# A change to a kernel

A Trainium2 kernel in raw Bass. Each change is traced through the code before it is run; then its result is given, and at the end why.

## The inputs

The reference program's inputs, by name, type and shape:

~~~text
x: float32 [16, 64, 128]
ctx_1024: float32 [16, 1601, 128]
mask_BxS2_bk0: bool [16, 1601]
L0_xattn_Wq: float32 [128, 1024]
L0_xattn_Wkv: float32 [128, 2048]
L0_xattn_Wo: float32 [1024, 128]
L0_xattn_ln1_w: float32 [128]
L0_xattn_ln1_b: float32 [128]
L0_xattn_ln2_w: float32 [128]
L0_xattn_ln2_b: float32 [128]
L0_attn_norm_w: float32 [128]
L0_attn_norm_b: float32 [128]
L0_attn_W_in: float32 [128, 256]
L0_attn_W_gate: float32 [128, 256]
L0_attn_W_dt: float32 [256, 256]
L0_attn_b_dt: float32 [256]
L0_attn_W_B: float32 [256, 16]
L0_attn_W_C: float32 [256, 16]
L0_attn_A_log: float32 [256, 16]
L0_attn_W_out: float32 [256, 128]
L0_ffn_g1: float32 [128]
L0_ffn_g2: float32 [128]
L0_ffn_Wq: float32 [128, 128]
L0_ffn_Wkc: float32 [32, 128]
L0_ffn_Wvc: float32 [32, 128]
L0_ffn_Wo: float32 [128, 128]
L0_ffn_Wr: float32 [8, 128]
L0_ffn_expert_bias: float32 [8]
L0_ffn_sW1: float32 [128, 128]
L0_ffn_sW2: float32 [128, 128]
L0_ffn_sW3: float32 [128, 128]
L0_ffn_eW1: float32 [8, 128, 128]
L0_ffn_eW2: float32 [8, 128, 128]
L0_ffn_eW3: float32 [8, 128, 128]
L1_xattn_g1: float32 [128]
L1_xattn_b1: float32 [128]
L1_xattn_g2: float32 [128]
L1_xattn_b2: float32 [128]
L1_xattn_Wq: float32 [128, 1024]
L1_xattn_Wkv: float32 [128, 2048]
L1_xattn_Wout: float32 [1024, 128]
L1_attn_in_proj_w: float32 [512, 128]
L1_attn_conv_w: float32 [256, 1, 4]
L1_attn_conv_b: float32 [256]
L1_attn_A_log: float32 [4]
L1_attn_dt_w: float32 [4, 256]
L1_attn_dt_b: float32 [4]
L1_attn_B_w: float32 [256, 256]
L1_attn_C_w: float32 [256, 256]
L1_attn_D: float32 [4]
L1_attn_ln_w: float32 [256]
L1_attn_ln_b: float32 [256]
L1_attn_out_proj_w: float32 [128, 256]
L1_ffn_w_gate: float32 [352, 128]
L1_ffn_w_up: float32 [352, 128]
L1_ffn_w_down: float32 [128, 352]
~~~

## The kernel

This version passes the check below. Parts that the changes do not touch are left out, as marked.

~~~python
from contextlib import ExitStack
import numpy as np
import concourse.bass as bass
from concourse import mybir
F32 = mybir.dt.float32
F16 = mybir.dt.float16
BF16 = mybir.dt.bfloat16
U8 = mybir.dt.uint8
U32 = mybir.dt.uint32
I32 = mybir.dt.int32
ALU = mybir.AluOpType
ACT = mybir.ActivationFunctionType
AX = mybir.AxisListType
P = 128
B, L, D = 16, 64, 128
TOK = B * L
NT = TOK // P
PAIRS = B // 2
S = 1601
CT = S // P
TAIL = S - CT * P
KT = CT + 1
H, DH = 16, 64
INNER = H * DH
HL = H * L
HALF = HL // 2
STEPS = 2 * (KT + 1)
# ... lines 28 to 35 left out
LN_EPS = 1e-5
RMS_EPS = 1e-6
class Steps:
    def __init__(self, eng, sem, base=0):
        self.eng, self.sem, self.base, self.n = eng, sem, base, 0
    def mark(self, ins):
        self.n += 1
        return ins.then_inc(self.sem, 1)
    def wait(self):
        self.eng.wait_ge(self.sem, self.base + self.n)
    def link(self, ins):
        self.mark(ins)
# ... lines 48 to 54 stand in the diff
        return v.tensor_scalar(t.bitcast(I32), val.bitcast(I32), 1, None, ALU.logical_shift_right)
    if k == 1:
        return v.tensor_scalar(out.bitcast(I32), t.bitcast(I32), -1.0, float(0x5F3759DF), ALU.mult, ALU.add)
    if k in (2, 6):
        return v.tensor_tensor(t, out, out, ALU.mult)
    if k == 3:
        return v.tensor_tensor(t, t, val, ALU.mult)
    if k == 4:
        return v.scalar_tensor_tensor(t, t, -10.0 / 3.0, t, ALU.add, ALU.mult)
    if k == 5:
        return v.scalar_tensor_tensor(out, t, 5.0, out, ALU.add, ALU.mult)
    if k == 7:
        return v.scalar_tensor_tensor(t, t, -0.5 * CUBE ** 3, val, ALU.mult, ALU.mult)
    return v.scalar_tensor_tensor(out, t, 1.5 * CUBE, out, ALU.add, ALU.mult)
def rsqrt(v, steps, out, val, t):
    for k in range(RSQRT_STEPS):
# ... lines 71 to 88 left out
def cross_attention(nc, glob, name, ctx_dram, mask_dram, w_dram):
    masked = mask_dram is not None
    ident, fold, xres = glob["ident"], glob["fold"], glob["xres"]
    with ExitStack() as st:
        def sb(n, shape, dt=F32):
            return st.enter_context(nc.sbuf_tensor(f"{name}_{n}", shape, dt))
        def sem(n):
            return glob["sem"](f"{name}_{n}")
        psum = st.enter_context(nc.psum_tensor(f"{name}_psum", [P, 8, 512], F32))
        lnT_hi, lnT_lo = sb("lnT_hi", [P, TOK], F16), sb("lnT_lo", [P, TOK], F16)
        latT_hi, latT_lo = sb("latT_hi", [P, TOK], F16), sb("latT_lo", [P, TOK], F16)
        lat_hi, lat_lo = sb("lat_hi", [P, NT, D], F16), sb("lat_lo", [P, NT, D], F16)
        qk_hi, qk_lo = ([sb(f"qk_{part}{s}", [P, H, D], F16) for s in range(2)] for part in ("hi", "lo"))
        vo_c, vo_l = sb("vo_c", [P, H, D + 1]), sb("vo_l", [P, H, D + 1])
        vec = sb("vec", [P, 4])
        w1, b1, w2, b2 = (vec[:, k:k + 1] for k in range(4))
        x_both = [sb(f"x_both{k}", [P, 2, KT, D], F16) for k in range(2)]
        xT_both = [sb(f"xT_both{k}", [P, 2, KT * P], F16) for k in range(2)]
# ... lines 107 to 113 stand in the diff
        raw_in = [sem(f"raw_in{k}") for k in range(2)]
        prep_ready, prep_act, prep_dve = sem("prep_ready"), sem("prep_act"), sem("prep_dve")
        fold_ready, lat_ready, dve_steps = sem("fold_ready"), sem("lat_ready"), sem("dve_steps")
        latT_hi_ready, lat16_ready, prep_done = sem("latT_hi_ready"), sem("lat16_ready"), sem("prep_done")
        qk_hi_ready, qk_lo_ready, lnT_ready, lnT_hi_ready, latT_lo_ready = (
            sem(n) for n in ("qk_hi_ready", "qk_lo_ready", "lnT_ready", "lnT_hi_ready", "latT_lo_ready"))
        x_kept = [sem(f"x_kept{k}") for k in range(2)]
# ... lines 121 to 125 left out
        def load_raw(sp, n, par, i):
            src = ctx_dram[bass.ds(n, 1), :, :].rearrange("o s d -> (o s) d")
            sp.dma_start(raw[par][:, 0:CT, :], src[0:CT * P, :].rearrange("(p j) d -> p j d", j=CT)).then_inc(raw_in[par], 16)
            sp.dma_start(raw[par][0:TAIL, CT, :], src[CT * P:S, :]).then_inc(raw_in[par], 16)
            sp.dma_start(raw[par][TAIL:P, CT, :], src[S - P:S - TAIL, :]).then_inc(raw_in[par], 16)
# ... lines 131 to 140 left out
        def load_xT_rest(sp, n, par):
            turned_part(sp, n, par, 0, FRONT, KT).then_inc(xT_back[par], 16)
            turned_part(sp, n, par, 1, 0, KT).then_inc(xT_low[par], 16)
# ... lines 144 to 152 left out
        def halves(pool, n):
# ... lines 154 to 156 left out
            pool.tensor_copy(x16[:, 0, :, :], xt[:, :, :]).then_inc(x_hi_ready, 1)
            wait_alone(pool, x_hi_ready, n + 1)
            pool.tensor_tensor(x16[:, 1, :, :], xt[:, :, :], x16[:, 0, :, :], ALU.subtract).then_inc(x16_ready, 1)
        x_step = [None]
        def context_stats(v, wait, n, par, i, part):
            if part == 0:
                x_step[0] = Steps(v, norm_steps, n * NORM_STEPS)
                v.wait_ge(raw_in[par], (i + 1) * 48)
            steps = x_step[0]
            if part < 4:
                for j in range(4 * part, min(4 * part + 4, KT)):
                    steps.mark(v.bn_stats(xstats[:, j, :], raw[par][:, j, :]))
            elif part == 4:
# ... lines 170 to 181 stand in the diff
        def context_normal(pool, wait, n, par):
            if not (isinstance(n, int) and n == 0):
# ... lines 184 to 190 stand in the diff
            eng.wait_ge(sem, value)
        with ExitStack() as pre:
            def tmp(n, shape, dt=F32):
                return pre.enter_context(nc.sbuf_tensor(f"{name}_{n}", shape, dt))
            Wq, Wkv = tmp("Wq", [P, INNER]), tmp("Wkv", [P, 2 * INNER])
            Wo = tmp("Wo", [P, H // 2, D])
# ... lines 197 to 239 left out
            with nc.Block() as block:
# ... lines 241 to 310 left out
                def _(act):
                    for n in range(N_PREP):
                        if n in by_act:
                            act.wait_ge(prep_ready, n + 1)
                            out, src = copy_of(n, by_act[n])
                            act.activation(out, src, ACT.Copy).then_inc(prep_act, 1)
                        elif n == LATX:
                            act.wait_ge(prep_ready, n + 1)
                            act.activation(latT_hi[:, :], slot_of(n), ACT.Copy).then_inc(latT_hi_ready, 1)
                            act.wait_ge(lnT_ready, 1)
                            act.activation(lnT_hi[:, :], lnT[:, :], ACT.Copy).then_inc(lnT_hi_ready, 1)
                        elif n in halved:
                            act.wait_ge(prep_ready, n + 1)
                            k = halved[n] - 1
                            act.activation(heads_of(qk_hi[k // 2], 8 * (k % 2)), by_heads(n), ACT.Copy).then_inc(qk_hi_ready, 1)
                @block.gpsimd
                def _(pool):
                    if not masked:
                        pool.memset(xt[:, :, D - 1:D], 1.0).then_inc(ones_ready, 1)
# ... lines 330 to 336 left out
                    pool.tensor_tensor(lat_lo[:, :, :], latx[:, :, :], lat_hi[:, :, :], ALU.subtract).then_inc(lat16_ready, 1)
                @block.vector
                def _(v):
                    steps = Steps(v, dve_steps)
                    for t in range(NT):
                        steps.mark(v.bn_stats(stats[:, t, :], xres[:, t, :]))
                    steps.wait()
                    for t in range(NT):
                        steps.mark(v.bn_aggr(mv[:, t, :], stats[:, t, :]))
                    v.wait_ge(vec_in, 16 * 4)
                    for f, w, b in ((F1, w1, b1), (F2, w2, b2)):
                        steps.link(v.tensor_scalar(f[:, :], fold[:, :], w, None, ALU.mult))
                        ins = steps.mark(v.tensor_copy(f[:, D - 1:D], b))
                    steps.wait()
                    v.tensor_copy(vo_c[:, :, D:D + 1], ident[:, D - 1:D].unsqueeze(1).to_broadcast([P, H, 1]))
                    v.tensor_copy(vo_l[:, :, D:D + 1], ident[:, D - 1:D].unsqueeze(1).to_broadcast([P, H, 1])).then_inc(fold_ready, 1)
                    twice_normal(v, steps, mv, roots, rt, rv, LN_EPS)
                    for t in range(NT):
                        steps.mark(v.tensor_scalar(lat[:, t, :], xres[:, t, :], mv[:, t, 0:1], r2[:, t:t + 1], ALU.subtract, ALU.mult))
                    steps.wait()
                    v.tensor_copy(latx[:, :, 0:D - 1], lat[:, :, 0:D - 1]).then_inc(lat_ready, 1)
                    v.memset(latx[:, :, D - 1:D], 1.0).then_inc(lat_ready, 1)
                    for n in range(N_PREP):
# ... lines 360 to 363 left out
                        elif n == LAT:
                            v.wait_ge(prep_ready, n + 1)
                            v.tensor_scalar(lnT[:, :], slot_of(n), w2, b2, ALU.mult, ALU.add).then_inc(lnT_ready, 1)
                        elif n == LATX:
                            v.wait_ge(latT_hi_ready, 1)
                            v.tensor_tensor(latT_lo[:, :], slot_of(n), latT_hi[:, :], ALU.subtract).then_inc(latT_lo_ready, 1)
                            v.wait_ge(lnT_hi_ready, 1)
                            v.tensor_tensor(lnT_lo[:, :], lnT[:, :], lnT_hi[:, :], ALU.subtract).then_inc(prep_done, 1)
                        elif n in halved:
                            k = halved[n] - 1
                            v.wait_ge(qk_hi_ready, k + 1)
                            v.tensor_tensor(heads_of(qk_lo[k // 2], 8 * (k % 2)), by_heads(n), heads_of(qk_hi[k // 2], 8 * (k % 2)),
                                            ALU.subtract).then_inc(qk_lo_ready, 1)
# ... lines 377 to 379 left out
def twice_normal(v, steps, mv, roots, rt, rv, eps2):
    var = mv[:, :, 1:2].rearrange("p t o -> p (t o)")
    steps.mark(v.tensor_scalar(rv[:, 1, :], var, 1.0 + eps2, LN_EPS * eps2, ALU.mult, ALU.add))
    steps.link(v.tensor_scalar(rv[:, 0, :], var, LN_EPS, None, ALU.add))
    rsqrt(v, steps, *(x[:, :, :].rearrange("p k t -> p (k t)") for x in (roots, rv, rt)))
def attention_loop(nc, glob, name, st, sb, sem, psum, held, mask_dram, context_stats, context_normal):
# ... lines 386 to 389 left out
    KW = KT * P
    NC_ = HL // P
    TAIL2 = TAIL + TAIL % 2
    MAXW = CT * P + TAIL2 + L
# ... lines 394 to 407 left out
    sum_c, sum_l = sb("sum_c", [P, H, 2, L]), sb("sum_l", [P, H, 2, L])
# ... lines 409 to 413 left out
    if masked:
        mrow = [sb(f"mrow{k}", [P, S], U8) for k in range(2)]
        mcol = [sb(f"mcol{k}", [P, KT], U8) for k in range(2)]
        brow = sb("brow", [P, MAXW], BF16)
        bcol = [sb(f"bcol{k}", [P, KT]) for k in range(2)]
# ... lines 419 to 424 left out
    aux_ready, aux_free, hi_ready = sem("aux_ready"), sem("aux_free"), sem("hi_ready")
    later_q_used = sem("later_q_used")
    m_ready, const_in, shift_ready, shift_in = sem("m_ready"), sem("const_in"), sem("shift_ready"), sem("shift_in")
    s_ready, p32_ready, p_hi_ready, p_lo_ready, pv_done = (
        sem("s_ready"), sem("p32_ready"), sem("p_hi_ready"), sem("p_lo_ready"), sem("pv_done"))
    sum_out = sem("sum_out")
    score = [psum[:, k, :] for k in range(RING)]
    acc = [psum[:, 4 + k, :] for k in range(2)]
    aux = psum[:, 6:8, :].rearrange("p a b -> p (a b)")
# ... lines 434 to 436 left out
    LAST = STEPS - 1
# ... lines 438 to 448 left out
    def items(par, first, last, pre=False):
# ... lines 450 to 456 left out
        if not pre and par == 0 and not first:
# ... lines 458 to 468 left out
    def base_items(i, par, first, lat=1):
        outs = 0 if first else OUT_ITEMS
# ... lines 471 to 474 left out
    class At:
        def __init__(self, i, par, first, last, near):
            self.i, self.par, self.first, self.last = i, par, first, last
            self.b = i * 2 + par
            self.half = i * (2 * STEPS) + par * STEPS
            self.n, self.npar, self.ni = self.b + 1, 1 - par, i + par
            self.items = items(par, first, last)
            self.base = base_items(i, par, first)
# ... lines 483 to 486 left out
        def place(self, item):
            return aux
        def before(self, item, bank):
            return self.free(item, bank) - 2
        def ready(self, item, bank=1):
            return 2 * (base_items(self.i, self.par, self.first, 0) + self.index[item]) + 1 + bank
# ... lines 493 to 508 left out
    def every(eng, before, body):
        before(Pre())
        def pair(i, first, last, near=False):
            for par in range(2):
                body(At(i, par, first, last, near))
# ... lines 514 to 523 left out
    def queries_part(a, bank, aux, q, k):
        src = aux[:, 512 * bank:512 * bank + 512].rearrange("p (c h k l) -> p c h k l", h=2, k=2, l=L)[:, :, :, k, :]
        c = (a % 2) * (NC_ // 2) + bank * (NC_ // 4)
        if k == 0:
            dst = q[a // 2][0][:, c:c + NC_ // 4, :].rearrange("p c (h l) -> p c h l", l=L)
        else:
            dst = q[:, (a // 2) * HL + c * P:(a // 2) * HL + (c + NC_ // 4) * P].rearrange("p (c h l) -> p c h l", h=2, l=L)
        return dst, src
    def later_part(s, q, half):
        c = slice(half * NC_ // 2, (half + 1) * NC_ // 2)
# ... lines 534 to 540 left out
    def add_heads(eng, steps):
        n = H
        while n > 1:
            n //= 2
            steps.link(eng.tensor_tensor(prod[:, 0:n, :], prod[:, 0:n, :], prod[:, n:2 * n, :], ALU.add))
    with nc.Block() as block:
        @block.sync
        def _(sp):
            def load_mask(n, par):
# ... lines 550 to 552 left out
                sp.dma_start(mcol[par][0:TAIL, CT:KT], one[CT * P:S].rearrange("(p o) -> p o", o=1)).then_inc(mask_in[par], 16)
            def row_of(q):
                return q[P - 1:P, :, :]
            def rows(at):
                if at.npar == 0:
                    sp.wait_ge(aux_free, at.free(("q", Q_ITEMS - 1)))
# ... lines 559 to 575 left out
            def body(at):
# ... lines 577 to 584 left out
                if at.has_next2:
                    if not masked:
                        store_x(sp, at.b + 2)
                    wait_alone(sp, s_ready, at.half + 2 * FRONT)
                    sp.wait_ge(held["prep_done"], 1)
                    load_xT_front(sp, at.b + 2, at.par)
                    wait_alone(sp, s_ready, at.half + 2 * KT)
                    sp.wait_ge(held["prep_done"], 1)
                    load_xT_rest(sp, at.b + 2, at.par)
                    wait_alone(sp, pv_done, at.half + 2 * KT)
# ... lines 595 to 598 left out
        def _(pe):
            def scores(u, par, half, b, i):
# ... lines 601 to 604 left out
                if u == 2 * KT and par == 0:
                    pe.wait_ge(pair_ready, i + 1)
                s = 1 if j == KT else 0
                k_hi, k_lo = (latTp[0][:, :], latTp[1][:, :]) if s else (
                    xT_hi[par][:, j * P:(j + 1) * P], xT_lo[par][:, j * P:(j + 1) * P])
                if not (isinstance(half, int) and half + u < RING):
                    pe.wait_ge(p_lo_ready, half + u - RING + 1)
# ... lines 612 to 615 left out
            def products(u, at):
                j, r = u // 2, u % RING
                pe.wait_ge(p_lo_ready, at.half + u + 1)
                if j == KT:
                    rows = slice(L * at.par, L * at.par + L)
                    out, v_hi, v_lo, start, stop = aux[:, (u % 2) * HALF:(u % 2) * HALF + HALF], latp[0][rows, :], latp[1][rows, :], True, True
# ... lines 622 to 625 left out
                if u == 0:
                    pe.wait_ge(x_kept[at.par], (at.i + 1) * 16)
                    if not (at.first and at.par == 0):
                        pe.wait_ge(sum_out, at.b)
                pe.matmul(out, v_hi, p_hi[r][rows, :], start=start, stop=False)
                pe.matmul(out, v_hi, p_lo[r][rows, :], start=False, stop=False)
                pe.matmul(out, v_lo, p_hi[r][rows, :], start=False, stop=stop).then_inc(pv_done, 1)
            def outputs(a, at):
                for j, h in enumerate(out_heads(a)):
                    pe.matmul(out_place(j, at), sum_c[:, h, :, :].rearrange("p a l -> p (a l)"), vo_c[:, h, :], start=True, stop=False)
                    ins = pe.matmul(out_place(j, at), sum_l[:, h, :, :].rearrange("p a l -> p (a l)"), vo_l[:, h, :], start=False, stop=True)
                return ins
            def aux_item(at, item):
                kind, a = item
                aux = at.place(item)
                def free(bank):
                    n = at.before(item, bank)
                    if n is not None:
                        pe.wait_ge(aux_free, n)
                if kind == "q":
                    for bank in range(2):
                        free(bank)
                        for k in range(H // 4):
                            h = (a % 2) * (H // 2) + bank * (H // 4) + k
                            out, s, pair = aux[:, 512 * bank + k * P:512 * bank + (k + 1) * P], a // 2, bass.ds(at.n * L, 2 * L)
# ... lines 651 to 655 left out
                if kind == "max":
# ... lines 657 to 665 left out
                    for bank in range(2):
# ... lines 667 to 669 left out
                        ins = pe.matmul(aux[:, 512 * bank:512 * bank + w], lhs, xT_hi[at.npar][:, k:k + w], start=True, stop=True)
                        if a % 2 == 1 and bank == 1:
                            ins = pe.matmul(aux[:, 512 + w:512 + w + L], q_hi[1][at.npar][:, a // 2, :],
                                            latT_hi[:, bass.ds(at.n * L, L)], start=True, stop=True)
# ... lines 674 to 676 left out
                if kind == "turn":
                    if isinstance(at, Pre):
                        keep_clock(pe, aux[:, 512:1024], ident, 14)
                    pe.wait_ge(m_ready, at.n + 1)
                    ins = pe.transpose(aux[0:NC_, 0:P], m8[:, :], ident[:, :])
                elif kind == "out":
                    ins = outputs(a, aux)
# ... lines 684 to 690 left out
            def body(at):
                for u in range(STEPS):
                    if u + AHEAD < STEPS:
                        scores(u + AHEAD, at.par, at.half, at.b, at.i)
                    elif at.has_next and u > LAST - AHEAD + HOLD:
                        k = u + AHEAD - STEPS
                        for k in range(0 if k == HOLD else k, k + 1):
                            scores(k, at.npar, at.half + STEPS, at.n, at.ni)
                    todo = [x for x in at.items.get(u, []) if x[0] != "lat"]
                    if len(todo) > 1:
                        aux_item(at, todo.pop(0))
                    if u == LAST - 1:
                        pe.wait_ge(aux_free, at.free(("lat", 0)) - 2)
                    products(u, at)
                    for item in todo:
                        aux_item(at, item)
            every(pe, before, body)
            k = base_items(PAIRS, 0, False) - EVEN_ITEMS
            pe.wait_ge(aux_free, 2 * k)
            for a in range(OUT_ITEMS):
                outputs(a, last_place(a)).then_inc(aux_ready, 2)
        @block.scalar
        def _(act):
            def parts(at, item):
                kind, a = item
                if kind != "q":
                    return
                if a == 0 and not isinstance(at, Pre):
                    act.wait_ge(later_q_used, LATER_PARTS * (at.i + 1))
                    if not at.first:
                        act.wait_ge(sum_steps, at.i * SUM_STEPS)
                for bank in range(2):
                    act.wait_ge(aux_ready, at.ready(item, bank))
                    later, src = queries_part(a, bank, at.place(item), later_q, 1)
                    act.activation(later, src, ACT.Copy, scale=Q_UNIT)
                    high, src = queries_part(a, bank, at.place(item), q_hi, 0)
                    act.activation(high, src, ACT.Copy, scale=Q_UNIT).then_inc(hi_ready, 1)
            def probabilities(u, at):
                j, r = u // 2, u % RING
                rows = slice(L * at.par, L * at.par + L) if j == KT else slice(0, P if j < CT else TAIL)
                bias = {"bias": bcol[at.par][rows, j:j + 1]} if masked and j < KT else {}
                if masked and u == 0:
                    act.wait_ge(bcol_ready, at.b + 1)
                act.wait_ge(s_ready, at.half + u + 1)
                if not (at.first and at.par == 0 and u < RING):
# ... lines 736 to 752 stand in the diff
                for k in range(2):
# ... lines 754 to 760 stand in the diff
                return pool.tensor_tensor(lo, whole, hi, ALU.subtract)
            def later_high(at):
                wait_alone(pool, hi_ready, at.n * HI_PARTS)
                if not at.first:
                    wait_alone(pool, s_ready, at.half)
                for half in range(2):
                    for s in range(2):
                        dst, src = later_part(s, q_hi, half)
                        pool.tensor_copy(dst, src).then_inc(hi_ready, 2)
            def later_low(at):
                for half in range(2):
                    for s in range(2):
                        wait_alone(pool, hi_ready, at.n * HI_PARTS + half * 4 + 2 * (s + 1))
                        lo, whole = later_part(s, q_lo, half)
                        hi, _ = later_part(s, q_hi, half)
                        low(whole, lo, hi).then_inc(later_q_used, 1)
            add_mask = dict(scalar1=-1.0, scalar2=BIG, op0=ALU.add, op1=ALU.mult)
# ... lines 778 to 785 left out
            def mask_col(n, par, i, exps=None):
# ... lines 787 to 791 left out
                pool.tensor_scalar(bcol[par][0:TAIL, CT:KT], mcol[par][0:TAIL, CT:KT], **add_mask).then_inc(bcol_ready, 1)
# ... lines 793 to 797 left out
            def outputs(pair, free):
                steps = Steps(pool, sum_steps, pair * SUM_STEPS)
                pool.wait_ge(aux_free, free)
# ... lines 801 to 803 left out
                steps.mark(pool.tensor_tensor(tile, tile, prod[:, 0:1, :], ALU.add))
# ... lines 805 to 816 left out
            def body(at):
                if at.has_next:
                    if masked:
                        mask_col(at.n, at.npar, at.ni, None if at.first and at.par == 0 else at.half - 2)
# ... lines 821 to 823 left out
                if at.par == 0 and not at.first:
                    wait_alone(pool, pv_done, at.half)
# ... lines 826 to 832 left out
                if at.par == 0 and not at.first:
# ... lines 834 to 836 left out
        def _(v):
# ... lines 838 to 842 left out
            def consume(at, item):
                kind, a = item
                aux = at.place(item)
                if kind == "q":
                    for bank in range(2):
                        v.wait_ge(hi_ready, at.n * HI_PARTS + 2 * a + bank + 1)
                        (hi, src), (lo, _) = (queries_part(a, bank, aux, q, 0) for q in (q_hi, q_lo))
                        v.scalar_tensor_tensor(lo, src, Q_UNIT, hi, ALU.mult, ALU.subtract).then_inc(aux_free, 1)
                if kind == "max":
# ... lines 852 to 854 left out
                    for bank in range(2):
                        w0 = MAX0 * (a % 2) + 512 * bank
                        w = min(512, (MAX0, MAXW)[a % 2] - w0)
                        src, m = aux[:, 512 * bank:512 * bank + w], mx[:, c, 2 * (a % 2) + bank:2 * (a % 2) + bank + 1]
                        if masked:
                            if isinstance(at, Pre):
                                v.wait_ge(aux_free, at.free(item, bank) - 2)
                            wait_alone(v, aux_ready, at.ready(item, bank))
                            ins = v.tensor_tensor_reduce(junk[:, 512 * bank:512 * bank + w], src, brow[:, w0:w0 + w], 1.0, -3.4e38, ALU.add, ALU.max, m)
# ... lines 864 to 866 left out
                        ins.then_inc(aux_free, 1)
                    if a == 2 * NC_ - 3:
                        v.wait_ge(const_in, (at.n + 1) * 16)
                        v.tensor_tensor(shift[:, :, :], const_rows[:, :, 0, :], const_rows[:, :, 1, :],
                                        ALU.add).then_inc(const_ready, 1)
                    if a == 2 * NC_ - 1:
                        v.wait_ge(aux_free, at.free(item))
                        v.tensor_reduce(m8[:, :], mx[:, :, :], AX.X, ALU.max).then_inc(m_ready, 1)
                elif kind == "turn":
                    v.wait_ge(aux_ready, at.ready(item))
                    v.wait_ge(const_ready, at.n + 1)
                    if not (isinstance(at.n, int) and at.n == 0):
                        v.wait_ge(shift_in, at.n * 16)
                    turned = aux[0:NC_, 0:P].unsqueeze(1).to_broadcast([NC_, 2, P])
                    v.tensor_tensor(shift_rows[:, :, 0, :], shift[:, :, :], turned, ALU.subtract)
# ... lines 882 to 887 stand in the diff
                if a == 0 and used is not None:
                    v.wait_ge(later_q_used, used)
                if a == 0 and not (isinstance(pair, int) and pair == 0):
                    v.wait_ge(sum_steps, pair * SUM_STEPS)
                heads = out_heads(a)
                for g in range(0, len(heads), 3):
                    hs = heads[g:g + 3]
                    src = at[:, 512 * (g // 3):512 * (g // 3) + (D + 1) * len(hs)].rearrange("p (h d) -> p h d", d=D + 1)
                    steps.mark(v.reciprocal(rec[:, hs[0]:hs[0] + len(hs)], src[:, :, D]))
                steps.wait()
# ... lines 898 to 902 left out
                ins.then_inc(aux_free, 2)
            def before(at):
                for item in at.index:
                    consume(at, item)
                    if item == ("q", Q_ITEMS - 1) and not masked:
                        for part in range(4, STATS_PARTS):
                            context_stats(v, wait_alone, 1, 1, 0, part)
            def body(at):
                for u in range(STEPS):
                    j, r = u // 2, u % RING
# ... lines 913 to 918 stand in the diff
                    for item in at.items.get(u - LAG, []):
                        if item[0] == "out":
                            project(item[1], aux, at.ready(item), at.i - 1, LATER_PARTS * (at.i + 1))
                        else:
                            consume(at, item)
# ... lines 924 to 929 stand in the diff
            v.wait_ge(aux_free, 2 * (k + OUT_ITEMS))
            steps = Steps(v, out_steps, PAIRS * OUT_STEPS)
            add_heads(v, steps)
            tile = xres[:, PAIRS - 1:PAIRS, :]
            steps.mark(v.tensor_tensor(tile, tile, prod[:, 0:1, :], ALU.add))
def normal_stats(v, steps, src, stats, mv):
    for t in range(src.shape[1]):
        steps.mark(v.bn_stats(stats[:, t, :], src[:, t, :]))
    steps.wait()
    for t in range(src.shape[1]):
        steps.mark(v.bn_aggr(mv[:, t, :], stats[:, t, :]))
    steps.wait()
def selective_scan(nc, glob, w):
# ... lines 943 to 948 left out
    with ExitStack() as st:
        def sb(n, shape, dt=F32):
            return st.enter_context(nc.sbuf_tensor(f"{name}_{n}", shape, dt))
        def sem(n):
            return glob["sem"](f"{name}_{n}")
        psum = st.enter_context(nc.psum_tensor(f"{name}_psum", [P, 8, 512], F32))
# ... lines 955 to 986 left out
        def half(c):
            return slice(c * CW, (c + 1) * CW)
        class Of:
            def __init__(self, s):
                self.i, self.s, self.q, self.first = s // 2, s, s % 2, s == 0
# ... lines 992 to 1001 left out
        with nc.Block() as block:
# ... lines 1003 to 1026 left out
            def _(pool):
                pool.wait_ge(norm_ready, 2)
                pool.tensor_tensor(xres[:, :, :], xres[:, :, :], u[:, :, :], ALU.add).then_inc(res_ready, 1)
# ... lines 1030 to 1043 left out
            def _(pe):
                def product(dst, parts, made):
                    for c in range(HALVES):
                        for n, (a, b) in enumerate(parts):
                            ins = pe.matmul(dst[:, half(c)], a, b[:, half(c)], start=n == 0, stop=n == len(parts) - 1)
# ... lines 1049 to 1074 left out
                def rows(o):
                    if o.first:
# ... lines 1077 to 1082 left out
                def sums(s, q, start, stop):
                    for k in range(KH):
                        pe.wait_ge(read_ready, s * KH + k + 1)
                        for c in range(HALVES):
                            ins = pe.matmul(y[k][:, half(c)], ident[:, :], read[q][k][:, half(c)], start=start, stop=stop)
# ... lines 1088 to 1109 left out
            def _(act):
                act.activation(pick[:, :, :], ident[0:2 * N, 0:N].unsqueeze(2).to_broadcast([2 * N, N, P]), ACT.Copy).then_inc(pick_ready, 1)
                act.wait_ge(in_turned, 1)
                act.activation(W_inT[:, :], slot[2][:, 0:DI], ACT.Copy).then_inc(inT_ready, 1)
# ... lines 1114 to 1116 left out
                act.activation(W_fold[:, :], slot[3][:, 0:WIDE], ACT.Copy).then_inc(fold_ready, 1)
# ... lines 1118 to 1124 left out
                act.activation(bc[:, :], slot[3][0:2 * N, :], ACT.Copy).then_inc(bc_ready, 1)
# ... lines 1126 to 1130 left out
                def body(o):
                    for k in range(KH):
                        if o.first:
                            act.wait_ge(dt_ready, k + 1)
                        for c in range(HALVES):
                            if not (o.first and k == 0):
                                act.wait_ge(state_ready, o.states(k, c - 1))
                            act.activation(decay[c], dt[k][:, half(c)], ACT.Exp, scale=A[:, k, o.s:o.s + 1]).then_inc(decay_ready, 1)
                    if o.first:
                        for k in range(KH):
                            act.wait_ge(gate_made, k + 1)
                            act.activation(gate[k][:, :], slot[k], ACT.Copy).then_inc(gate_copied, 1)
# ... lines 1143 to 1147 left out
            def _(v):
                steps = Steps(v, steps_v)
                normal_stats(v, steps, xres, stats, mv)
                twice_normal(v, steps, mv, roots, rt, rv, LN_EPS)
                for x, r in ((xn, r2), (u, r1)):
                    for t in range(NT):
                        ins = v.tensor_scalar(x[:, t, :], xres[:, t, :], mv[:, t, 0:1], r[:, t:t + 1], ALU.subtract, ALU.mult)
# ... lines 1155 to 1159 left out
                for k in range(KH):
# ... lines 1161 to 1165 left out
                    v.memset(dt[k][:, :].rearrange("p (b l) -> p b l", l=L)[:, :, 0:1], 1e30).then_inc(dt_ready, 1)
                def body(o):
                    v.wait_ge(b_ready, o.s + 1)
                    for k in range(o.mine()):
                        if not o.first:
                            v.wait_ge(state_ready, o.states(k) - KH * HALVES)
                        v.tensor_tensor(drive[k][:, :], dtz[k][:, :], b_row, ALU.mult).then_inc(drive_ready, 1)
                    for k in range(KH):
# ... lines 1174 to 1180 left out
                        for c in range(HALVES):
                            v.wait_ge(decay_ready, o.states(k, c + 1))
                            v.tensor_tensor_scan(state[o.q][k][:, half(c)], decay[c], (drive[k] if here else drive_p)[:, half(c)], 0.0,
                                                 ALU.mult, ALU.add).then_inc(state_ready, 1)
# ... lines 1185 to 1187 left out
                for c in range(HALVES):
                    for k in range(KH):
                        v.wait_ge(summed, (N - 1) * KH + k + 1)
                        v.tensor_tensor(drive[k][:, half(c)], y[k][:, half(c)], gate[k][:, half(c)], ALU.mult).then_inc(gated, 1)
                v.wait_ge(res_ready, 1)
                res = xres[:, :, :].rearrange("p t d -> p (t d)")
                for c in range(HALVES):
                    v.wait_ge(out_made, c + 1)
                    steps.mark(v.tensor_tensor(res[:, half(c)], res[:, half(c)], slot[2][:, half(c)], ALU.add))
                steps.wait()
def expert_block(nc, glob, w):
    name, ident, xres = "moe", glob["ident"], glob["xres"]
    NE, TOP, NH, DK = 8, 2, 4, 32
# ... lines 1201 to 1206 left out
    with ExitStack() as st:
        def sb(n, shape, dt=F32):
            return st.enter_context(nc.sbuf_tensor(f"{name}_{n}", shape, dt))
        def sem(n):
            return glob["sem"](f"{name}_{n}")
        psum = st.enter_context(nc.psum_tensor(f"{name}_psum", [P, 8, 512], F32))
# ... lines 1213 to 1222 left out
        less, probs = ([sb(f"{n}{g}", [P, GT, NH, L]) for g in range(GROUPS)] for n in ("less", "probs"))
# ... lines 1224 to 1245 left out
        with nc.Block() as block:
# ... lines 1247 to 1262 left out
            def _(pool):
                pool.iota(number[:, :], pattern=[[1, NE]], base=0, channel_multiplier=0).then_inc(counted, 1)
                pool.wait_ge(x1_ready, GROUPS)
                pool.tensor_tensor(xres[:, :, :], xres[:, :, :], u[:, :, :], ALU.add).then_inc(res_ready, 1)
# ... lines 1267 to 1372 left out
            def _(act):
                def weights(n, src):
                    items = WT_ITEMS[n]
                    act.wait_ge(wt_made, n + 1)
                    if n == 0:
                        act.activation(WT[:, 0:VR, :].rearrange("p j d -> p (j d)"), src[:, 0:VR * P], ACT.Copy)
                        act.activation(WT[:, VR, 0:WR], src[:, VR * P:VR * P + WR], ACT.Copy)
                        act.activation(WT[:, O, :], src[:, O * P:(O + 1) * P], ACT.Copy).then_inc(wt_ready, 1)
                    else:
                        act.activation(WT[:, items[0]:items[-1] + 1, :].rearrange("p j d -> p (j d)"), src[:, 0:len(items) * P], ACT.Copy).then_inc(wt_ready, 1)
# ... lines 1383 to 1387 left out
                act.activation(nxT[:, :], slot[1], ACT.Copy, scale=vec[:, 0:1]).then_inc(nxT_ready, 1)
                act.wait_ge(q_made, 1)
                act.activation(qT[:, :], slot[2], ACT.Copy).then_inc(q_ready, 1)
                act.wait_ge(v_made, 1)
                act.activation(vals[:, :, :, :].rearrange("p t b d -> p (t b d)"), slot[2][:, 0:2 * NT * DK], ACT.Copy).then_inc(v_ready, 1)
# ... lines 1393 to 1398 left out
                act.activation(probsT[0][:, :, :, :].rearrange("p t k c -> p (t k c)"), slot[0], ACT.Copy).then_inc(pT_ready, 1)
                for g in range(GROUPS):
                    act.wait_ge(ho_made, g + 1)
                    act.activation(heads_outT[g][:, :], psum[:, 4 + g, :], ACT.Copy).then_inc(ho_ready, 1)
                act.wait_ge(xf_turned, 1)
                act.activation(xfT[:, :], slot[0], ACT.Copy, scale=vec[:, 1:2]).then_inc(xfT_ready, 1)
# ... lines 1405 to 1415 left out
            def _(v):
# ... lines 1417 to 1428 left out
                for g in range(GROUPS):
                    steps.link(v.tensor_reduce(mxs[g][:, :, :], scores(g), AX.X, ALU.max))
                    v.tensor_tensor(less[g][:, :, :, :], scores(g), mxs[g][:, :, :].unsqueeze(3).to_broadcast(blocks), ALU.subtract).then_inc(less_ready, 1)
# ... lines 1432 to 1438 left out
                for g in range(GROUPS):
                    v.wait_ge(o_made, g + 1)
                    part = u[:, g * GT:(g + 1) * GT, :].rearrange("p t d -> p (t d)")
                    v.tensor_tensor(part, part, psum[:, 6 + g, :], ALU.add).then_inc(x1_ready, 1)
# ... lines 1443 to 1458 left out
                def add(e):
                    v.wait_ge(down_made, e + 1)
                    if e == 0:
                        v.wait_ge(res_ready, 1)
                        res = xres[:, :, :].rearrange("p t d -> p (t d)")
                        v.tensor_tensor(res, res, slot[2], ALU.add).then_inc(added, 1)
# ... lines 1465 to 1476 left out
                v.tensor_tensor(lg[:, :, :], logits, bias_r[:, :].unsqueeze(1).to_broadcast(wide), ALU.add).then_inc(lg_read, 1)
                v.wait_ge(lg_read, 1)
                steps.link(v.tensor_reduce(col[0][:, :], lg[:, :, :], AX.X, ALU.max))
                v.tensor_tensor(lg[:, :, :], lg[:, :, :], col[0][:, :].unsqueeze(2).to_broadcast(wide), ALU.subtract).then_inc(rw_less, 1)
# ... lines 1481 to 1486 left out
                steps.wait()
                for t in range(NT):
                    steps.mark(v.max_index(place[:, t, :], best[:, t, :], rw[:, t, :]))
                v.tensor_tensor(col[0][:, :], best[:, :, 1], best[:, :, 0], ALU.subtract).then_inc(top_less, 1)
                steps.wait()
# ... lines 1492 to 1501 left out
                steps.wait()
                v.tensor_tensor(comb[:, :, :], eq[0][:, :, :], eq[1][:, :, :], ALU.add).then_inc(comb_ready, 1)
# ... lines 1504 to 1510 left out
def three_parts(v, steps, src, parts, rest, high, ready):
# ... lines 1512 to 1515 left out
    steps.wait()
    for g in (1, 2):
        r = slice(32 * g, 32 * g + 32)
        ins = steps.mark(v.tensor_copy(parts[r, :], rest[r, :]))
    steps.wait()
# ... lines 1521 to 1523 left out
def state_space_block(nc, glob, w, w_next):
    name, ident, xres = "ssd", glob["ident"], glob["xres"]
    DI, NH, DC = 256, 4, 4
# ... lines 1527 to 1531 left out
    with ExitStack() as st:
        def sb(n, shape, dt=F32):
            return st.enter_context(nc.sbuf_tensor(f"{name}_{n}", shape, dt))
        def sem(n):
            return glob["sem"](f"{name}_{n}")
        psum = st.enter_context(nc.psum_tensor(f"{name}_psum", [P, 8, 512], F32))
# ... lines 1538 to 1542 left out
        until, after, unseen = sb("until", [P, P]), sb("after", [P, P]), sb("unseen", [P, P])
# ... lines 1544 to 1577 left out
        with nc.Block() as block:
# ... lines 1579 to 1599 left out
            def _(pool):
# ... lines 1601 to 1612 left out
                pool.memset(unseen[0:L, L:P], -1e30).then_inc(masks_ready, 1)
                pool.wait_ge(xtok_ready, 2)
                pool.wait_ge(vectors_in, VECTORS_IN)
                pool.tensor_tensor(xskip[:, :, :, :],
                                   xtok[:, :, :, :], skip[:, :].unsqueeze(1).unsqueeze(3).to_broadcast([P, NT, NH, L]), ALU.mult).then_inc(skip_ready, 1)
# ... lines 1618 to 1729 left out
            def _(act):
# ... lines 1731 to 1733 left out
                act.activation(WT[:, 0:6, :].rearrange("p j d -> p (j d)"), slot[0][:, 0:6 * P], ACT.Copy).then_inc(wt_ready, 1)
                act.activation(dtwT[:, :, :].rearrange("p k h -> p (k h)"), slot[0][:, 6 * P:6 * P + KH * NH], ACT.Copy).then_inc(wt_ready, 1)
                act.wait_ge(turned, 1)
                act.activation(uT[:, :], slot[2], ACT.Copy).then_inc(uT_ready, 1)
# ... lines 1738 to 1744 left out
                act.activation(bT[0][:, :], slot[3], ACT.Copy).then_inc(bc_ready_a, 1)
                act.wait_ge(c_made, 1)
                act.activation(cT[0][:, :], slot[1], ACT.Copy).then_inc(bc_ready_a, 1)
# ... lines 1748 to 1751 left out
                for g in range(2):
                    act.wait_ge(xtok_made, g + 1)
                    act.activation(xtok[:, 4 * g:4 * g + 4, :, :].rearrange("p t h c -> p (t h c)"), slot[g], ACT.Copy).then_inc(xtok_ready, 1)
# ... lines 1755 to 1769 left out
            def _(v):
# ... lines 1771 to 1800 left out
                raw = slot[3][:, 0:NT * NH].rearrange("p (t h) -> p t h", h=NH)
# ... lines 1802 to 1822 left out
                def sums(n):
# ... lines 1824 to 1826 left out
                    v.tensor_tensor(yt[:, 2 * n:2 * n + 2, :].rearrange("p t c -> p (t c)"), psum[:, 2 * (n % 2), :],
                                    xskip[:, 2 * n:2 * n + 2, :, :].rearrange("p t h c -> p (t h c)"), ALU.add).then_inc(y_ready, 1)
# ... lines 1829 to 1855 left out
    steps.link(v.tensor_reduce(scale, x, AX.X, ALU.max, apply_absolute_value=True))
# ... lines 1857 to 1865 left out
def fp4_block(nc, glob):
# ... lines 1867 to 1873 left out
    with ExitStack() as st:
        def sb(n, shape, dt=F32):
            return st.enter_context(nc.sbuf_tensor(f"{name}_{n}", shape, dt))
        def sem(n):
            return glob["sem"](f"{name}_{n}")
        psum = st.enter_context(nc.psum_tensor(f"{name}_psum", [P, 8, 512], F32))
# ... lines 1880 to 1890 left out
        with nc.Block() as block:
# ... lines 1892 to 1934 left out
            def _(act):
                def turned(g):
                    act.wait_ge(u_turned, g + 1)
                    act.activation(uT[g][:, :], psum[:, 4 + g, :], ACT.Copy).then_inc(uT_ready, 1)
# ... lines 1939 to 1946 left out
                for t in range(NT):
# ... lines 1948 to 1951 left out
                    act.activation(hT[t % 2][0:FREST, FT - 1, :], psum[0:FREST, 4 + t % 2, (FT - 1) * P:FT * P], ACT.Copy).then_inc(hT_ready, 1)
            @block.vector
            def _(v):
# ... lines 1955 to 1961 left out
                for g in range(UG):
                    for t in range(g * UT, (g + 1) * UT):
                        steps.mark(v.tensor_scalar(u[:, t, :], xres[:, t, :], mv[:, t, 0:1], r1[:, t:t + 1], ALU.subtract, ALU.mult))
                    steps.wait()
# ... lines 1966 to 2027 left out
    arrays, ins = {}, {}
# ... lines 2029 to 2031 left out
        ins[name] = nc.dram_tensor(f"in_{name}", a.shape, mybir.dt.from_np(a.dtype), kind="ExternalInput").ap()
# ... lines 2033 to 2036 left out
~~~

## The check

Each version is built for the chip and then run in the instruction-level simulator with its race detector on. The run must end, and the outputs must be finite and agree with the reference within bounds. A version can fail by a data race, a semaphore race, a deadlock, NaN or inf, wrong values, a read of memory that it has not written, or a refusal by the build. The simulator fills memory that was never written with NaN and refuses most reads of bytes that still belong to an earlier tile.

## Change 1, to the kernel above

~~~diff
--- before.py
+++ after.py
@@ -48,7 +48,7 @@
         self.wait()
 RSQRT_STEPS = 2 + 4 + 3
 CUBE = 0.375
-NORM_STEPS = 2 * KT + 1 + RSQRT_STEPS
+NORM_STEPS = KT + 5 + 1 + RSQRT_STEPS
 STATS_PARTS = 4 + 2 + RSQRT_STEPS
 def rsqrt_step(v, k, out, val, t):
     if k == 0:
@@ -107,7 +107,8 @@
         if not masked:
             raw = [sb(f"raw{k}", [P, KT, D]) for k in range(2)]
             xt, x16 = sb("xt", [P, KT, D]), sb("x16", [P, 2, KT, D], F16)
-            xstats, xmv = sb("xstats", [P, KT, 6]), sb("xmv", [P, KT, 2])
+            xstats = sb("xstats", [P, KT, 6])
+            xd, xm2, xd2, xmean, xvar = (sb(n, [P, KT]) for n in ("xd", "xm2", "xd2", "xmean", "xvar"))
             xr, xrt, xrv = sb("xr", [P, KT]), sb("xrt", [P, KT]), sb("xrv", [P, KT])
         kept_rows = glob["kept_rows"]
         vec_in, k_in, v_in, q_in, o_in = sem("vec_in"), sem("k_in"), sem("v_in"), sem("q_in"), sem("o_in")
@@ -170,12 +171,18 @@
                 if not (isinstance(n, int) and n == 0):
                     wait(v, xt_ready, n)
                 wait(v, norm_steps, steps.base + steps.n)
-                for j in range(KT):
-                    steps.mark(v.bn_aggr(xmv[:, j, :], xstats[:, j, :]))
+                (even, even_m2), (odd, odd_m2) = ((xstats[:, :, k + 1], xstats[:, :, k + 2]) for k in (0, 3))
+                steps.mark(v.tensor_tensor(xd[:, :], even, odd, ALU.subtract))
+                steps.mark(v.tensor_tensor(xm2[:, :], even_m2, odd_m2, ALU.add))
+                steps.wait()
+                steps.mark(v.scalar_tensor_tensor(xmean[:, :], xd[:, :], -0.5, even, ALU.mult, ALU.add))
+                steps.mark(v.scalar_tensor_tensor(xd2[:, :], xd[:, :], 0.25, xd[:, :], ALU.mult, ALU.mult))
+                steps.wait()
+                steps.mark(v.scalar_tensor_tensor(xvar[:, :], xm2[:, :], 1.0 / D, xd2[:, :], ALU.mult, ALU.add))
             else:
                 steps.wait()
                 if part == 5:
-                    steps.mark(v.tensor_scalar(xrv[:, :], xmv[:, :, 1:2].rearrange("p t o -> p (t o)"), LN_EPS, None, ALU.add))
+                    steps.mark(v.tensor_scalar(xrv[:, :], xvar[:, :], LN_EPS, None, ALU.add))
                 else:
                     steps.mark(rsqrt_step(v, part - 6, xr[:, :], xrv[:, :], xrt[:, :]))
             assert part < STATS_PARTS - 1 or steps.n == NORM_STEPS
@@ -184,7 +191,7 @@
                 pool.wait_ge(x16_ready, n)
             wait(pool, norm_steps, (n + 1) * NORM_STEPS)
             for j in range(KT):
-                ins = pool.tensor_scalar(xt[:, j, 0:D - 1], raw[par][:, j, 0:D - 1], xmv[:, j, 0:1], xr[:, j:j + 1],
+                ins = pool.tensor_scalar(xt[:, j, 0:D - 1], raw[par][:, j, 0:D - 1], xmean[:, j:j + 1], xr[:, j:j + 1],
                                          ALU.subtract, ALU.mult)
             ins.then_inc(xt_ready, 1)
         def wait_for(eng, sem, value):
@@ -736,17 +743,12 @@
                     act.wait_ge(pv_done, at.half + u - RING + 1)
                 act.activation(p_hi[r][rows, :], score[r][rows, :], ACT.Exp, scale=SCORE_UNIT, **bias).then_inc(p_hi_ready, 1)
                 act.activation(score[r][rows, :], score[r][rows, :], ACT.Exp, scale=SCORE_UNIT, **bias).then_inc(p32_ready, 1)
-            def latents_sums(done, par):
-                act.wait_ge(pv_done, done)
-                act.activation(sum_l[:, :, par, :], aux.rearrange("p (h l) -> p h l", l=L), ACT.Copy).then_inc(aux_free, 2)
             def before(at):
                 for item in at.index:
                     parts(at, item)
             def body(at):
                 for u in range(STEPS):
                     probabilities(u, at)
-                    if u == 1 and not (at.first and at.par == 0):
-                        latents_sums(at.half, 1 - at.par)
                     for item in at.items.get(u - LAG, []):
                         parts(at, item)
                 act.wait_ge(pv_done, at.half + 2 * KT)
@@ -754,7 +756,6 @@
                     ins = act.activation(sum_c[:, 8 * k:8 * k + 8, at.par, :], acc[k].rearrange("p (h l) -> p h l", l=L), ACT.Copy)
                 ins.then_inc(sum_out, 1)
             every(act, before, body)
-            latents_sums(B * STEPS, 1)
         @block.gpsimd
         def _(pool):
             def low(whole, lo, hi):
@@ -882,6 +883,9 @@
                     v.tensor_tensor(shift[:, :, :], shift[:, :, :], turned, ALU.subtract).then_inc(aux_free, 2)
                     v.wait_ge(aux_free, at.free(item))
                     v.tensor_tensor(shift_rows[:, :, 1, :], shift[:, :, :], shift_rows[:, :, 0, :], ALU.subtract).then_inc(shift_ready, 1)
+            def latents_sums(done, par):
+                v.wait_ge(pv_done, done)
+                v.tensor_copy(sum_l[:, :, par, :], aux.rearrange("p (h l) -> p h l", l=L)).then_inc(aux_free, 2)
             def project(a, at, ready, pair, used=None):
                 steps = Steps(v, out_steps, pair * OUT_STEPS + 2 * a)
                 v.wait_ge(aux_ready, ready)
@@ -913,6 +917,8 @@
                     rows = slice(L * at.par, L * at.par + L) if j == KT else slice(0, P if j < CT else TAIL)
                     v.wait_ge(p32_ready, at.half + u + 1)
                     v.tensor_tensor(p_lo[r][rows, :], score[r][rows, :], p_hi[r][rows, :], ALU.subtract).then_inc(p_lo_ready, 1)
+                    if u == 1 and not (at.first and at.par == 0):
+                        latents_sums(at.half, 1 - at.par)
                     soon, later = stats_parts(u) if at.has_next2 and not masked else ((), ())
                     for part in soon:
                         context_stats(v, wait_alone, at.b + 2, at.par, at.i + 1, part)
@@ -924,6 +930,7 @@
                     for part in later:
                         context_stats(v, wait_alone, at.b + 2, at.par, at.i + 1, part)
             every(v, before, body)
+            latents_sums(B * STEPS, 1)
             k = base_items(PAIRS, 0, False) - EVEN_ITEMS
             for a in range(OUT_ITEMS):
                 project(a, last_place(a), 2 * (k + a + 1 - B), PAIRS - 1)
~~~

### Trace

1. Hunks in the diff's order.
 - `NORM_STEPS` becomes `KT + 5 + 1 + RSQRT_STEPS`; it scales every `norm_steps` wait.
 - `xmv` [P, 13, 2] goes; `xd, xm2, xd2, xmean, xvar`, each [P, 13] fp32, come in.
 - Part 4 of `context_stats` replaces 13 `bn_aggr` by five DVE instructions on `xstats`; part 5 reads `xvar`.
 - `context_normal` on Pool reads `xmean[:, j:j + 1]` in place of `xmv[:, j, 0:1]`.
 - ACT loses `latents_sums`: its definition, the call at `u == 1` of each half but the first, and the call after `every`. It read `aux` (banks 6 and 7), wrote `sum_l` and added 2 to `aux_free`.
 - DVE gains the same three as a `tensor_copy`.

2. Step count. S = 1601, so CT = 12, TAIL = 65, KT = 13. Parts 0 to 3 mark 4 + 4 + 4 + 1 = 13 `bn_stats`; part 4 marks 2 + 2 + 1 = 5; part 5 marks 1; parts 6 to 14 mark 9. The total is 28, and 13 + 5 + 1 + 9 = 28. `STATS_PARTS` = 15 is unaffected. The assertion `steps.n == NORM_STEPS` holds and Pool's `(n + 1) * NORM_STEPS` is reached by the last mark.

3. Arithmetic. For k = 0 and 3 the columns are 1, 2 and 4, 5: mean and sum of squares of the even and the odd elements, if `bn_stats` stores count, mean and count times variance. Then `xmean` = even - 0.5(even - odd), `xvar` = (m2e + m2o)/128 + 0.25 d². This is the exact merge of two halves of 64. The Trainium skill does not state the six-column layout; the names and the 1/D factor agree with each other.

4. Does every new read on DVE follow its write? `wait(v, norm_steps, steps.base + steps.n)` covers the `bn_stats`. `xd` and `xm2` do not depend on each other; `steps.wait()` follows. `xmean` and `xd2` read `xd` after it; a second `steps.wait()` precedes `xvar`. Part 5 begins with `steps.wait()` before it reads `xvar`. The skill's VectorE page warns that same-engine read-after-write needs a semaphore; each one has it. `xstats` is rewritten by the next context only after that part 5 wait, which covers its last readers.

5. Could DVE overwrite `xmean` while Pool still reads the previous context's? `wait(v, xt_ready, n)` stands ahead of part 4's writes, and `xt_ready` rises on Pool's last `tensor_scalar` of `context_normal`. For n = 1 it waits for 1. Closed. Operands are fp32 SBUF tensors, all starting at partition 0; the tensors' own sizes grow by 260 - 104 = 156 bytes a partition.

6. Is the DVE copy legal? `aux` is [P, 1024] in PSUM, viewed as [P, 16, 64]; `sum_l[:, :, par, :]` is [P, 16, 64] in SBUF. One PSUM input, fp32 out. VectorE may read PSUM, so the copy is allowed.

7. Could the move deadlock? At u = 1 of half b, DVE has done `p_lo` of u = 0 and 1 and waits for `pv_done >= at.half`. The last product of the previous half needs `p_lo_ready` up to `at.half`, already given. PE's `products(LAST)` has no wait on this copy, since `pe.wait_ge(aux_free, at.free(("lat", 0)) - 2)` asks only for what precedes it. PE items of the new half need the copy's +2, which DVE gives at u = 1 before `consume` of that trip. The value of LAG is left out; with LAG at least 1 no item of the half is consumed earlier. No cycle appears.

8. What did the removed ACT block order besides `sum_l`? ACT's body ends with
 `ins = act.activation(sum_c[:, 8 * k:8 * k + 8, at.par, :], acc[k]..., ACT.Copy)` and `ins.then_inc(sum_out, 1)`. ACT's queue is strict FIFO, and `latents_sums` came after those copies. So its +2 on `aux_free` also carried the completion of `sum_c`. Now the +2 comes from DVE, and the last one, after `every`, carries no such thing. Which readers of `sum_c` leaned on it?

9. Readers inside the loop. `outputs(a, aux)` on PE reads `sum_c` and `sum_l` of the previous pair. PE's `products` at u == 0 waits `pe.wait_ge(sum_out, at.b)`: at half b = 2 it needs 2, both `sum_c` copies of pair 0. An out item issued after that product is safe. The placement of items is left out, so this closes only for items after `products(0, at)`. `sum_l` itself is guarded by `at.before(item, bank)` where that wait is made; that line of the "out" branch is left out.

10. Readers after the loop. B = 16, STEPS = 28. PE's tail is printed without a gap:
 `every(pe, before, body)`, `k = base_items(PAIRS, 0, False) - EVEN_ITEMS`, `pe.wait_ge(aux_free, 2 * k)`, then `outputs(a, last_place(a)).then_inc(aux_ready, 2)`.
 `outputs` holds only matmuls and no wait. It takes `sum_c[:, h, :, :]`, both values of par. The last `sum_out` wait on PE is at u == 0 of half 15 and needs 15, so it covers halves 0 to 14. The sixteenth copy, par = 1 of half 15, raises `sum_out` to 16, and nothing on PE waits for 16.

11. Is there another path from that copy to PE? ACT starts it after `pv_done >= at.half + 2 * KT` = 420 + 26 = 446. DVE's final `latents_sums(B * STEPS, 1)` waits for `pv_done >= 448`, an event of PE, then adds 2 to `aux_free`. DVE's latest knowledge of ACT is `p32_ready` for u = 27, which ACT signals ahead of the `sum_c` copies in its own order. `p_lo_ready` passes on no more than that. So `aux_free >= 2 * k` can hold while ACT is still copying `acc[0]` or `acc[1]` into `sum_c`. Before the change ACT's own final `latents_sums` followed the copies and closed this.

12. Size of the window. ACT copies two banks of 512 columns after the product 446; DVE copies 1024 columns after 448. The times are similar, so a stale or half-written `sum_c` is possible and bad timing is not excluded. With or without that, ACT's write of `sum_c` and PE's read of it are unordered, as is ACT's read of `acc` against any final output placed in those banks; `last_place` is left out.

13. Weighing. The statistics rewrite closes: counts, waits and algebra agree, subject to the `bn_stats` layout. The moved copy keeps `sum_l` and `aux` ordered. The fault is the lost ordering of the last half's `sum_c` against the final `outputs` matmuls; it stands on every schedule as an absent edge, and a race detector meets it before values are compared. The forecast is a data race on `sum_c` between ACT and PE.

Verdict before the run: it fails with a data race (chance of passing: 6 in 100).

### Result

The version failed with a data race.

~~~text
RaceCondition: Single-core race (core 0)
READ(x0_sum_c) without proper synchronization with prior op WRITE(x0_sum_c) which is Activation instruction #1068, but this READ is only synchronized with Activation instructions through #1067.
Prior Instruction I-5413 : ACT Activation wait:S[x0_pv_done]>=446 out=[dt.float32@x0_sum_c_set+64:[[2048, 128], [128, 8], [1, 64]]] in=[dt.float32@x0_psum_set+2048:[[4096, 128], [1, 512]], 0, 1, 0] func=ActivationFunctionType.Copy 
Current Instruction I-4197 :  PE Matmult wait:S[x0_aux_free]>=682 out=[dt.float32@x0_psum_set:[[4096, 128], [1, 129]]] in=[dt.float32@x0_vo_c_set:[[2064, 128], [1, 129]], dt.float32@x0_sum_c_set:[[2048, 128], [1, 128]]] start_tensor_calc=True stop_tensor_calc=False tile_size=(128, 128) tile_position=(0, 0) 
~~~

## Trying a fix

Step 10 found it: PE's final `outputs` matmul I-4197 waits for `aux_free` >= 682, while ACT's I-5413 (#1068, after `pv_done` >= 446) still writes `x0_sum_c`. PE needs `sum_out` >= B = 16 there, which also orders ACT's read of `acc`.

~~~diff
--- before.py
+++ after.py
@@ -715,4 +715,5 @@
             k = base_items(PAIRS, 0, False) - EVEN_ITEMS
             pe.wait_ge(aux_free, 2 * k)
+            pe.wait_ge(sum_out, B)
             for a in range(OUT_ITEMS):
                 outputs(a, last_place(a)).then_inc(aux_ready, 2)
~~~

ACT raises `sum_out` once per half, on the second copy, so 16 arrives after both last `sum_c` writes. ACT's last copies need only `pv_done` 446, which PE has already passed, so the new wait closes no cycle. It adds no memory and changes no count. The remaining risk is a fault this race hid: an in-loop "out" item placed too early, or values from the `bn_stats` layout. Both seem unlikely. Chance of passing: 88 in 100.

The patched version passed the check.

The run confirms that the race is gone and no further fault shows in the simulator; the patched version was not run on a chip. The patch cures the fault and gives up only the overlap of PE's final `outputs` with the last copies. "need only `pv_done` 446" is too narrow: in ACT's queue they also stand behind the activations of u = 27. A wait for `sum_out` >= 16 on DVE before its final `latents_sums` should serve too, if `2 * k` counts that copy's +2; that version was not run.

## Why change 1 failed

The rule is the Trainium skill's: engines synchronize only through semaphores, and unsynced access to one memory is a real hazard. An increment on a compute instruction vouches for its own engine's earlier compute and for what that engine had waited for, not for another engine's work beyond that.

Before the change the final `latents_sums` stood behind the last copies on ACT's FIFO queue, so its +2 also said that they were done. A chip could without that read a stale or half-written `sum_c` (not run).

The trace in hindsight. Steps 8, 10 and 11 decided it, and for the last +2 they hold. Step 3 rested on an assumed `bn_stats` layout, step 7 on an unseen LAG, and step 9 on unseen item placement; the pass of the patched version settles these for the simulator only. Step 12 left `last_place` open: the message puts the first final output at offset 0, bank 0, and shows no later one. For `acc` the added wait orders both ACT reads before any final output. The runs showed no second fault.

To carry over. When an increment moves to another engine, list what its old queue position also proved complete, and check that each reader or writer that relied on it, the tail after the loop included, is still ordered after it, for example by its own wait or by a wait on the engine that now gives the increment.
